# A change to a kernel

A Trainium2 kernel in raw Bass. Each change is traced through the code before it is run; then its result is given, and at the end why.

## The inputs

The reference program's inputs, by name, type and shape:

~~~text
L0_attn_x: float32 [8, 512, 128]
L0_attn_q_proj_weight: float32 [128, 128]
L0_attn_k_proj_weight: float32 [128, 128]
L0_attn_v_proj_weight: float32 [128, 128]
L0_attn_o_proj_weight: float32 [128, 128]
L0_ffn_router_w: float32 [64, 128]
L0_ffn_e_bias: float32 [64]
L0_ffn_Wg: float32 [64, 128, 64]
L0_ffn_Wu: float32 [64, 128, 64]
L0_ffn_Wd: float32 [64, 64, 128]
L0_ffn_SWg: float32 [128, 128]
L0_ffn_SWu: float32 [128, 128]
L0_ffn_SWd: float32 [128, 128]
~~~

## The kernel

This version passes the check below. Parts that the changes do not touch are left out, as marked.

~~~python
import math
from contextlib import ExitStack
import concourse.bass as bass
from concourse import mybir
# ... lines 5 to 11 stand in the diff
P = 128
B, S, D = 8, 512, 128
NH, C = 16, 8
NT = S // P
E, I = 64, 64
PAIRS = E * I // P
SHARED = 0
UNITS = PAIRS + 1
# ... lines 20 to 26 stand in the diff
HG = 4
GROUPS = NH // HG
RING = 8
STACK_PAIRS = NH // 2
# ... lines 31 to 39 stand in the diff
FOUND = 1.0e38
HEAD_COLS = 1280
KB_AT = (0, 512, 1024, 896)
ST_PARTS = ((0,), (1, 3), (2,))
# ... lines 44 to 51 stand in the diff
MOE_EVEN = dict(u=0.6, a=0.25, b=0.85, d=2.9, h=1.6)
MOE_ODD = dict(u=0.65, a=0.15, b=0.7, d=2.95, h=0.9, hi=1.9, lo=2.0)
FINISH = dict(fin=1.95, finT=2.45, ln=(2.45, 2.5, 2.75), finx=3.75)
# ... lines 55 to 74 stand in the diff
    coef_at = tail_at + tail["tk"] + tk_pace * TK_STEPS + tail["coefT"]
    out.append((coef_at, "coefT", 0))
    out += [(max(moe_place("h", UNITS + 2 * j - 3) - UNITS, coef_at) + 0.1, "c", j) for j in range(2)]
    return out
# ... lines 79 to 83 left out
STEADY = attention_places(*STEADY_ARGS, HEAD, GROUP, TAIL)
PACKED = {n: attention_places(*args, PACKED_HEAD, PACKED_GROUP, PACKED_TAIL) for n, args in enumerate(PACKED_ARGS)}
# ... lines 86 to 90 left out
def moe_places():
    out = []
    for u in range(UNITS):
# ... lines 94 to 96 left out
        if u != SHARED:
            out.append((moe_place("h", u), "h", u))
    for j in range(2, PAIRS // 2):
        out.append((moe_place("h", 2 * j - 2) + 0.05, "c", j))
# ... lines 101 to 103 left out
def order(first_step, last_step, batches):
    out = []
    for n in batches:
        for at, kind, i in STEADY:
            if first_step <= math.floor(n + max((at - BEYOND) / UNITS, -2)) <= last_step:
                out.append((n * UNITS + at, kind, n, i))
        if first_step <= n <= last_step:
            out += [(n * UNITS + at, kind, n, i) for at, kind, i in moe_places()]
    return [(kind, n, i) for _, kind, n, i in sorted(out, key=lambda x: x[0])]
def prologue_order():
    here = set(order(-2, -1, range(B)))
    out = [(at, kind, n, i) for n in PACKED for at, kind, i in PACKED[n] if (kind, n, i) in here]
    assert len(out) == len(here)
    out += [(at, "wld", 0, j) for j, at in enumerate(WEIGHT_LOADS)]
    out += [(at, "chunk", 0, j) for j, at in enumerate(WEIGHT_SPLITS)]
    return [(kind, n, i) for _, kind, n, i in sorted(out, key=lambda x: x[0])]
BANK_SM = ("q", "k", "v", "mx", "mT")
BANK_O = ("pv", "ot", "attT", "oproj", "x1T", "router", "coefT", "finT")
LN = ("oproj", "finT")
class Segment:
    def __init__(self, tasks):
        self.tasks = tasks
        self.numbers = {}
        for kinds in (BANK_SM, BANK_O, LN, ("q", "k")) + tuple((k,) for k in {t[0] for t in tasks}):
            here = [t for t in tasks if t[0] in kinds]
            self.numbers[kinds] = {t: n + 1 for n, t in enumerate(here)}
    def nth(self, kinds, task):
        return self.numbers.get(kinds, {}).get(task, 0)
    def last(self, kinds, task):
        here = [t for t in self.tasks[:self.tasks.index(task)] if t[0] in kinds]
        return here[-1] if here else None
    def total(self, kinds):
        return len(self.numbers.get(kinds, {}))
# ... lines 137 to 144 stand in the diff
        def sb(name, shape, dt=F32):
            return ctx.enter_context(nc.sbuf_tensor(name, shape, dt))
        def bank(name):
            return ctx.enter_context(nc.psum_tensor(name, [P, 512], F32))
        def sem(name):
            return ctx.enter_context(nc.semaphore(name))
# ... lines 151 to 154 left out
        sgu_hi, sgu_lo = sb("sgu_hi", [P, 2 * P], F32R), sb("sgu_lo", [P, 2 * P], F32R)
        sd_sb = sb("sd_sb", [P, D])
        wq_sb, wk_sb, wv_sb, wo_sb = (sb(f"w{n}_sb", [P, D]) for n in "qkvo")
# ... lines 158 to 177 stand in the diff
        att = sb("att", [P, NT, D])
        y = sb("y", [P, NT, D])
        stats = sb("stats", [P, NT, 6])
# ... lines 181 to 183 left out
        x1 = sb("x1", [P, 2, NT, D])
        x1T = sb("x1T", [P, S])
# ... lines 186 to 200 left out
        w_sum = sb("w_sum", [P, NT])
        x1_hi, x1_lo = sb("x1_hi", [P, 2, S], F32R), sb("x1_lo", [P, 2, S], F32R)
        hid = sb("hid", [P, 3, S])
# ... lines 204 to 210 stand in the diff
        x_in = sem("x_in")
        xtok_in = sem("xtok_in")
# ... lines 213 to 219 stand in the diff
        maxrows_in = [sem(f"maxrows_in{g}") for g in range(GROUPS)]
        st_full, exp_done = sem("st_full"), sem("exp_done")
        probs_ready = sem("probs_ready")
        var_done, rstd_done, x1_done = sem("var_done"), sem("rstd_done"), sem("x1_done")
        x1hi_done, coef_done = sem("x1hi_done"), sem("coef_done")
        coef_stored = sem("coef_stored")
        c_in = [sem(f"c_in{j}") for j in range(2)]
        g_full, u_full, d_full = sem("g_full"), sem("u_full"), sem("d_full")
        tanh_done, a_done, b_done = sem("tanh_done"), sem("a_done"), sem("b_done")
        h_done = sem("h_done")
        hidhi_done = sem("hidhi_done")
        low_done = sem("low_done")
        acc_free = sem("acc_free")
        out_ready, out_stored = sem("out_ready"), sem("out_stored")
        dve_step = sem("dve_step")
        wq_in, wkv_in = sem("wq_in"), sem("wkv_in")
        w_in = sem("w_in")
        id_in = sem("id_in")
        split_in = [sem(f"split_in{j}") for j in range(5)]
        hi_done = sem("hi_done")
        lo_done = sem("lo_done")
        waiting_free = sem("waiting_free")
        zero_done = sem("zero_done")
        const_done = sem("const_done")
        wide, narrow = E * I // 2, E * I // 4
        waiting = probs[:, :, :].rearrange("p h c -> p (h c)")
        coef_flat = coef_b[:, :, :, :].rearrange("p a j t -> p (a j t)")
        chunks = [(SWgu, sgu_hi[:, :], sgu_lo[:, :], hid[:, 0, 0:2 * P], 0),
                  (Wg[:, 0:wide], wg_hi[:, 0:wide], wg_lo[:, 0:wide], waiting[:, 0:wide], 1),
                  (Wu[:, 0:wide], wu_hi[:, 0:wide], wu_lo[:, 0:wide], waiting[:, wide:2 * wide], 2)]
        for src, hi, lo, parts in ((Wg, wg_hi, wg_lo, (2, 3)), (Wu, wu_hi, wu_lo, (2, 3)), (Wd, wd_hi, wd_lo, (0, 1))):
            for part in parts:
                cols, half = slice(part * narrow, (part + 1) * narrow), part % 2
                chunks.append((src[:, cols], hi[:, cols], lo[:, cols],
                               coef_flat[:, half * narrow:(half + 1) * narrow], 3 + half))
        assert len(chunks) == CHUNKS
        small = [(wo_sb, woT), (rw_sb, rwT), (bias_sb, bias.unsqueeze(0).to_broadcast([P, E])),
                 (sd_sb, SWd), (wd_sb, Wd[:, PAIRS // 2 * D:])]
        block = ctx.enter_context(nc.Block())
        def after(eng, seg, s, kinds, task, per=1):
            n = seg.nth(kinds, task)
            if n:
                eng.wait_ge(s, n * per)
        def bank_free(eng, seg, s, kinds, task, banks=1):
            n = seg.nth(kinds, task) - banks
            if n > 0:
# ... lines 266 to 271 stand in the diff
            return sum(t[0] == "rs" and t[2] % RING_PAIRS == j % RING_PAIRS and (t[1], t[2]) <= (n, j)
                       for t in seg.tasks)
        @block.sync
        def _(sp):
            sp.dma_start(wq_sb[:, :], wqT).then_inc(wq_in, 16)
# ... lines 277 to 283 stand in the diff
                    task = (kind, n, i)
                    par = n % 2
                    if kind == "wld":
                        place = chunks[i][4]
                        if i - 2 >= SPLIT_BY_DVE:
                            sp.wait_ge(lo_done, i - 2 - SPLIT_BY_DVE + 1)
                        sp.dma_start(chunks[i][3], chunks[i][0]).then_inc(split_in[place], 16)
                    if kind == "ld":
                        after(sp, seg, sm_full, BANK_SM, ("v", n - 1, 0))
                        sp.dma_start(xT_sb[:, :], xT[n]).then_inc(x_in, 16)
# ... lines 294 to 299 stand in the diff
                    if kind == "rs" and (n, i) == (0, 1):
                        for dst, src in small:
                            sp.dma_start(dst[:, :], src).then_inc(w_in, 16)
# ... lines 303 to 332 stand in the diff
                    if kind == "c":
                        after(sp, seg, coef_stored, ("coefT",), ("coefT", n, 0), 16)
                        before = ("h", n, 2 * i - 2) if i >= 2 else ("h", n - 1, UNITS - 3 + 2 * i)
                        after(sp, seg, h_done, ("h",), before)
# ... lines 337 to 344 stand in the diff
                pe.matmul(psum[:, :], hi, x1_hi[:, par, :], start=True, stop=False)
                pe.matmul(psum[:, :], hi, x1_lo[:, par, :], start=False, stop=False)
                return pe.matmul(psum[:, :], lo, x1_hi[:, par, :], start=False, stop=True)
            def tasks(seg):
                for kind, n, i in seg.tasks:
                    task = (kind, n, i)
                    par = n % 2
                    if kind in BANK_SM:
                        bank_free(pe, seg, sm_free, BANK_SM, task, banks=2)
                        sm = sm_of(seg, task)
                    if kind in BANK_O:
                        bank_free(pe, seg, ob_free, BANK_O, task)
# ... lines 357 to 360 left out
                    if kind == "pv" and (n, i) == (0, 0):
                        pe.wait_ge(w_in, 16 * len(small))
                    if kind == "mx" and (n, i) == (0, 0):
                        pe.wait_ge(const_done, CONSTS)
                        pe.wait_ge(zero_done, 2)
                    if kind in ("q", "k"):
                        after(pe, seg, x_in, ("ld",), ("ld", n, 0), 16)
                        w = wq_sb if kind == "q" else wk_sb
                        pe.matmul(sm[:, :], w[:, :], xT_sb[:, :], start=True, stop=True).then_inc(sm_full, 1)
                    if kind == "v":
                        for t in range(NT):
                            mm = pe.matmul(sm[:, t * P:(t + 1) * P], xT_sb[:, t * P:(t + 1) * P], wv_sb[:, :],
                                           start=True, stop=True)
                        mm.then_inc(sm_full, 1)
# ... lines 375 to 405 stand in the diff
                        for kb in range(NT):
                            wide = S - kb * P
                            for j in range(HG):
                                c0 = (HG * i + j) * VW
                                mm = pe.matmul(ob[32 * j:32 * j + 32, kb * P:S], v_sb[:, par, kb, c0:c0 + 32],
                                               probs[:, j, KB_AT[kb]:KB_AT[kb] + wide],
                                               start=(kb == 0), stop=(kb == NT - 1))
                        mm.then_inc(ob_full, 1)
                    if kind == "ot" or kind == "attT" or kind == "x1T" or kind == "finT":
                        if kind == "x1T":
                            after(pe, seg, x1_done, ("x1",), ("x1", n, 0))
                        if kind == "finT":
                            after(pe, seg, acc_free, ("fin",), ("fin", n, 0))
                        for t in range(NT):
                            src = {"ot": ev[:, t * P:(t + 1) * P], "attT": att[:, t, :],
                                   "x1T": x1[:, par, t, :], "finT": ev[:, t * P:(t + 1) * P]}[kind]
                            mm = pe.transpose(ob[:, t * P:(t + 1) * P], src, id_sb[:, :])
                        mm.then_inc(ob_full, 1)
                    if kind == "oproj" or kind == "router":
                        lhs, rhs, wide = (ev, wo_sb, D) if kind == "oproj" else (x1T, rw_sb, E)
                        for t in range(NT):
                            mm = pe.matmul(ob[:, t * wide:(t + 1) * wide], lhs[:, t * P:(t + 1) * P], rhs[:, :],
                                           start=True, stop=True)
                        mm.then_inc(ob_full, 1)
                    if kind == "coefT":
                        after(pe, seg, coef_done, ("coefT",), task)
                        for t in range(NT):
                            mm = pe.transpose(ob[0:E, t * P:(t + 1) * P], chosen[:, t, :], id_sb[:, :])
                        mm.then_inc(ob_full, 1)
                    if kind == "g":
# ... lines 436 to 439 left out
                        split_products(pg, hi, lo, par).then_inc(g_full, 1)
                    if kind == "u":
# ... lines 442 to 444 left out
                        split_products(pu, hi, lo, par).then_inc(u_full, 1)
                    if kind == "d":
                        if i == SHARED:
                            after(pe, seg, acc_free, ("fin",), ("fin", n - 1, 0))
                        first, last = i == 0, i == UNITS - 1
# ... lines 450 to 456 left out
                        else:
# ... lines 458 to 462 left out
                            pe.matmul(acc[:, :], w, hid[:, i % 3, :], start=first, stop=last).then_inc(d_full, 1)
            tasks(ALL)
        @block.scalar
        def _(act):
            def tasks(seg):
                for kind, n, i in seg.tasks:
                    task = (kind, n, i)
                    par = n % 2
                    if kind == "chunk":
                        _, hi, _, place, at = chunks[i]
                        act.wait_ge(split_in[at], 16 * sum(c[4] == at for c in chunks[:i + 1]))
                        act.activation(hi, place, ACT.Copy).then_inc(hi_done, 1)
                    if kind in ("q", "k"):
                        after(act, seg, sm_full, BANK_SM, task)
                        after(act, seg, parts_stored, ("q", "k"), ("k", n - 1, 0), 16 * PARTS)
                        act.activation(qk_parts[:, kind == "k", 0, :], sm_of(seg, task)[:, :], ACT.Copy)\
                            .then_inc(part1_done, 1)
                    if kind == "st":
                        h, part = divmod(i, 3)
                        after(act, seg, st_full, ("st",), task)
                        if (n, i) == (0, 0):
                            act.wait_ge(waiting_free, SPLIT_BY_DVE)
                        if part == 0 and h % HG == 0:
                            before = ("pv", n, h // HG - 1) if h else ("pv", n - 1, GROUPS - 1)
# ... lines 487 to 493 stand in the diff
                        act.activation(ev[:, :], ob[:, :], ACT.Copy).then_inc(ob_free, 1)
                    if kind == "x1T":
                        after(act, seg, ob_full, BANK_O, task)
# ... lines 497 to 499 left out
                        act.activation(x1_hi[:, par, :], ob[:, :], ACT.Copy).then_inc(x1hi_done, 1)
# ... lines 501 to 507 left out
                    if kind == "g":
                        after(act, seg, g_full, ("g",), task)
                        before = (n, i - 3) if i >= 3 else (n - 1, UNITS + i - 3)
                        if split_down(before[1]):
                            after(act, seg, low_done, ("lo",), ("lo", *before))
                        else:
                            after(act, seg, d_full, ("d",), ("d", *before))
                        act.activation(hid[:, i % 3, :], pg[:, :], ACT.Tanh, scale=0.5).then_inc(tanh_done, 1)
                    if kind == "hi":
                        after(act, seg, h_done, ("h",), ("h", n, i))
                        before = seg.last(("hi",), task)
                        if before:
                            after(act, seg, d_full, ("d",), ("d", *before[1:]))
                        act.activation(hid_hi[:, :], hid[:, i % 3, :], ACT.Copy).then_inc(hidhi_done, 1)
                    if kind == "fin":
                        after(act, seg, d_full, ("d",), ("d", n, UNITS - 1))
                        after(act, seg, ob_full, BANK_O, seg.last(("ot", "oproj", "finT"), task))
                        act.activation(ev[:, :], acc[:, :], ACT.Copy).then_inc(acc_free, 1)
# ... lines 526 to 536 stand in the diff
                    if kind == "chunk" and i >= SPLIT_BY_DVE:
# ... lines 538 to 556 stand in the diff
                        for diagonal in (blocks[:, 0:5:4, :], blocks[:, 7:9, :]):
                            ins = pool.affine_select(out=diagonal, in_=diagonal, compare_op=ALU.is_ge, fill=0.0,
                                                     base=0, pattern=[[0, 2], [1, P]], channel_multiplier=-1)
# ... lines 560 to 564 left out
                    if kind == "h":
                        after(pool, seg, b_done, ("b",), ("b", n, i))
                        half, j = divmod(i - 1, 2)
                        many = sum(t[0] == "c" and (t[1], t[2]) <= (n, half) and t[2] % 2 == half % 2
                                   for t in seg.tasks)
                        if many and seg.nth(("c",), ("c", n, half)):
                            pool.wait_ge(c_in[half % 2], 16 * many)
                        pool.tensor_tensor(hid[:, i % 3, :], hid[:, i % 3, :], coef_b[:, half % 2, j, :], ALU.mult)\
                            .then_inc(h_done, 1)
                    if kind == "lo":
                        after(pool, seg, hidhi_done, ("hi",), ("hi", n, i))
                        pool.tensor_tensor(hid_lo[:, :], hid[:, i % 3, :], hid_hi[:, :].bitcast(F32),
                                           ALU.subtract).then_inc(low_done, 1)
            tasks(ALL)
        @block.vector
        def _(dve):
            steps = [0]
            last_of = {}
            def done(ins, chain):
                steps[0] += 1
                ins.then_inc(dve_step, 1)
                last_of[chain] = steps[0]
# ... lines 587 to 593 stand in the diff
            def add_residual(seg, task, x_in):
                after(dve, seg, ob_full, BANK_O, task)
                dve.tensor_tensor(y[:, :, :].rearrange("p t d -> p (t d)"), ob[:, :],
                                  x_in.rearrange("p t d -> p (t d)"), ALU.add).then_inc(ob_free, 1)
            def norm_step(seg, i, task):
                if i == 0:
# ... lines 600 to 602 left out
                    done(last, "ln")
                elif i == 1:
                    ready("ln")
                    for t in range(NT):
                        last = dve.bn_aggr(mv[:, t, :], stats[:, t, :])
                    done(last, "ln")
                else:
                    ready("ln")
                    dve.tensor_scalar(var_eps[:, :], mv[:, :, 1], EPS, None, ALU.add).then_inc(var_done, 1)
            def normalise(seg, task, dst, s):
                after(dve, seg, rstd_done, LN, task)
                for t in range(NT):
                    last = dve.tensor_scalar(dst[:, t, :], y[:, t, :], mv[:, t, 0:1], rstd[:, t:t + 1],
                                             ALU.subtract, ALU.mult)
# ... lines 617 to 633 left out
            def routing_step(i):
# ... lines 635 to 637 left out
                elif i == 1:
                    last = dve.tensor_tensor(sfc[:, :].rearrange("p (t e) -> p t e", t=NT), th[:, :, :],
                                             bias_sb[:, :].unsqueeze(1).to_broadcast([P, NT, E]), ALU.add)
                elif i == 2:
                    dve.tensor_tensor(pair_hi[:, :], *pairs_of(sfc, NT * E), ALU.max)
                    last = dve.tensor_tensor(pair_lo[:, :], *pairs_of(sfc, NT * E), ALU.min)
# ... lines 644 to 651 left out
                elif i == 7:
                    last = dve.tensor_tensor(gs[:, :, 0:NG], pair_hi[:, 0:NT * NG].rearrange("p (t g) -> p t g", t=NT),
# ... lines 654 to 662 left out
                elif i == 12:
                    last = dve.tensor_tensor(sfc_groups, sfc_groups, g_mask[:, :, :].rearrange("p t g -> p (t g)")
# ... lines 665 to 670 left out
                elif i == 15:
                    last = dve.scalar_tensor_tensor(chosen[:, :, :], chosen[:, :, :], FOUND, th[:, :, :],
                                                    ALU.is_ge, ALU.mult)
                elif i == 16:
                    last = dve.reduce_sum(w_sum[:, :], chosen[:, :, :], AX_X)
                elif i == 17:
                    last = dve.tensor_scalar(w_sum[:, :], w_sum[:, :], 1e-20, None, ALU.add)
                elif i == 18:
                    last = dve.reciprocal(w_sum[:, :], w_sum[:, :])
                else:
                    dve.scalar_tensor_tensor(chosen[:, :, :], chosen[:, :, :], 0.5 * ROUTE_SCALE,
                                             w_sum[:, :].unsqueeze(2).to_broadcast([P, NT, E]),
                                             ALU.mult, ALU.mult).then_inc(coef_done, 1)
                    return
                done(last, "tk")
            def tasks(seg):
                steps[0] = 0
                last_of.clear()
                for kind, n, i in seg.tasks:
                    task = (kind, n, i)
                    par = n % 2
                    if kind == "chunk" and i < SPLIT_BY_DVE:
                        _, hi, lo, place, _ = chunks[i]
                        dve.wait_ge(hi_done, i + 1)
# ... lines 695 to 715 stand in the diff
                            ones = v_sb[:, half, :, 0:NH * VW].rearrange("p t (h e) -> p t h e", e=VW)[:, :, :, C]
                            last = dve.memset(ones, 1.0)
                        last.then_inc(const_done, 1)
                    if kind == "v":
                        after(dve, seg, sm_full, BANK_SM, task)
                        after(dve, seg, ob_full, BANK_O, ("pv", n - 2, GROUPS - 1))
                        dst = v_sb[:, par, :, 0:NH * VW].rearrange("p t (h e) -> p t h e", e=VW)[:, :, :, 0:C]
                        dve.tensor_copy(dst, sm_of(seg, task)[:, :].rearrange("p (t h c) -> p t h c", t=NT, c=C))\
                            .then_inc(sm_free, 1)
                    if kind == "mx":
                        h, part = divmod(i, 3)
                        after(dve, seg, sm_full, BANK_SM, task)
                        col = 0
                        for qb in MX_PARTS[part]:
                            wide = (qb + 1) * P
                            last = dve.tensor_tensor_reduce(
# ... lines 732 to 763 stand in the diff
                        o = ob[:, :].rearrange("p (t j e) -> p t j e", j=HG, e=32)
                        done(dve.reciprocal(rden[:, :, :], o[:, :, :, C]), "on")
                    if kind == "on":
                        ready("on")
                        o = ob[:, :].rearrange("p (t j e) -> p t j e", j=HG, e=32)
                        dst = att[:, :, i * HG * C:(i + 1) * HG * C].rearrange("p t (j c) -> p t j c", c=C)
# ... lines 770 to 776 stand in the diff
                    if kind == "x1":
                        normalise(seg, ("oproj", n, 0), x1[:, par], x1_done)
                    if kind == "x1T":
                        after(dve, seg, x1hi_done, ("x1T",), task)
                        dve.tensor_tensor(x1_lo[:, par, :], ob[:, :], x1_hi[:, par, :].bitcast(F32),
                                          ALU.subtract).then_inc(ob_free, 1)
                    if kind == "tk":
                        if i == 0:
                            after(dve, seg, ob_free, BANK_O, ("router", n, 0))
                        else:
                            ready("tk")
                        routing_step(i)
                    if kind == "a":
                        after(dve, seg, tanh_done, ("g",), ("g", n, i))
                        dve.scalar_tensor_tensor(hid[:, i % 3, :], hid[:, i % 3, :], 1.0, pg[:, :],
                                                 ALU.add, ALU.mult).then_inc(a_done, 1)
                    if kind == "b":
                        after(dve, seg, a_done, ("a",), ("a", n, i))
                        after(dve, seg, u_full, ("u",), ("u", n, i))
                        if i == SHARED:
                            ins = dve.scalar_tensor_tensor(hid[:, i % 3, :], hid[:, i % 3, :], 0.5, pu[:, :],
                                                           ALU.mult, ALU.mult)
                        else:
                            ins = dve.tensor_tensor(hid[:, i % 3, :], hid[:, i % 3, :], pu[:, :], ALU.mult)
                        ins.then_inc(b_done, 1)
# ... lines 802 to 808 stand in the diff
    import numpy as np
    import concourse.bacc as bacc
    from concourse.bass_utils import run_bass_kernel_spmd
    a = {k.removeprefix("L0_attn_").removeprefix("L0_ffn_"): np.asarray(v) for k, v in inputs.items()}
    quads = {k: a[k].reshape(E // 4, 2, 2, *a[k].shape[1:]) for k in ("Wg", "Wu", "Wd")}
    arrays = {
        "x": a["x"].reshape(B * S, D),
        "xT": a["x"].transpose(0, 2, 1),
        **{f"w{n}T": a[f"{n}_proj_weight"].reshape(NH, C, D).transpose(1, 0, 2).reshape(D, D).T for n in "qk"},
# ... lines 818 to 822 left out
        "SWgu": np.concatenate([a["SWg"], a["SWu"]], axis=1), "SWd": a["SWd"],
        "ident": np.eye(P, dtype=np.float32),
        "causal": np.where(np.arange(S)[None, :] > np.arange(P)[:, None] + S - P, -BIG, 0.0).astype(np.float32),
# ... lines 826 to 828 left out
    aps = {k: nc.dram_tensor(f"in_{k}", v.shape, mybir.dt.from_np(v.dtype), kind="ExternalInput").ap()
           for k, v in arrays.items()}
    out = nc.dram_tensor("out_0", (B * S, D), F32, kind="ExternalOutput").ap()
# ... lines 832 to 834 left out
~~~

## The check

Each version is built for the chip and then run in the instruction-level simulator with its race detector on. The run must end, and the outputs must be finite and agree with the reference within bounds. A version can fail by a data race, a semaphore race, a deadlock, NaN or inf, wrong values, a read of memory that it has not written, or a refusal by the build. The simulator fills memory that was never written with NaN and refuses most reads of bytes that still belong to an earlier tile.

## Change 1, to the kernel above

~~~diff
--- before.py
+++ after.py
@@ -5,7 +5,6 @@
 F32 = mybir.dt.float32
 F32R = mybir.dt.float32r
 BF16 = mybir.dt.bfloat16
-U32 = mybir.dt.uint32
 ALU = mybir.AluOpType
 ACT = mybir.ActivationFunctionType
 AX_X = mybir.AxisListType.X
@@ -20,7 +19,7 @@
 NG = 8
 GE = E // NG
 TK_STEPS = 20
-CONSTS = 5
+CONSTS = 3
 TOPG = 4
 ROUTE_SCALE = 2.5
 EPS = 1e-5
@@ -31,9 +30,10 @@
 RING_PAIRS = RING // 2
 SPLIT_BY_DVE = 3
 CHUNKS = 9
-PARTS = 3
+PARTS = 2
 QK_ROWS = PARTS * PARTS * C
-STACK = 96
+ROWS = QK_ROWS + PARTS
+TILE = 64
 VW = C + 1
 VPAD = NH * VW + 32 - VW
 BIG = 3.0e38
@@ -44,8 +44,8 @@
 MX_PARTS = ((0, 1), (2,), (3,))
 HEAD = dict(mx=(0.1, 0.43, 0.75), st=(0.15, 0.25, 0.7), mask=0.82)
 PACKED_HEAD = dict(mx=(0.1, 0.28, 0.75), st=(0.2, 0.2, 0.6), mask=0.92)
-GROUP = dict(mn=(-0.22, -0.15, 0.02, 0.14), mT=0.42, pv=0.05, ot=0.67, on=0.99)
-PACKED_GROUP = dict(mn=(-0.22, -0.2, -0.13, 0.19), mT=0.42, pv=0.1, ot=0.57, on=1.19)
+GROUP = dict(mn=(-0.22, 0.02), mT=0.42, pv=0.05, ot=0.67, on=0.99)
+PACKED_GROUP = dict(mn=(-0.2, 0.0), mT=0.42, pv=0.1, ot=0.57, on=1.19)
 TAIL = dict(attT=0.45, oproj=1.1, ln=(1.25, 1.25, 1.35), x1=2.25, x1T=3.15, router=4.15, tk=4.15, coefT=0.6)
 PACKED_TAIL = dict(attT=0.9, oproj=0.9, ln=(1.7, 1.7, 1.8), x1=2.7, x1T=3.7, router=4.15, tk=4.15,
                    coefT=0.8)
@@ -55,20 +55,22 @@
 def attention_places(max_at, st_at, pace, proj_at, stack_at, tail_at, tk_pace, head, group, tail):
     out = [(proj_at - 3.4, "ld", 0), (proj_at, "q", 0), (proj_at + 1, "k", 0), (proj_at + 2, "v", 0),
            (tail_at - 4, "ldtok", 0)]
-    for step in range(2):
-        out += [(proj_at + 0.5 + 0.4 * step, "qsplit", step), (proj_at + 1.5 + 0.4 * step, "ksplit", step)]
+    out += [(proj_at + 0.5, "qlo", 0), (proj_at + 1.5, "klo", 0)]
     for g in range(GROUPS):
         last = HG * (g + 1) * pace
         out += [(max_at + last + group["mT"] * pace, "mT", g)]
         out += [(st_at + last + group[kind] * pace, kind, g) for kind in ("pv", "ot", "on")]
-        out += [(max_at + last + off * pace, "mn", 4 * g + step) for step, off in enumerate(group["mn"])]
+        out += [(max_at + last + off * pace, "mn", 2 * g + step) for step, off in enumerate(group["mn"])]
     for j in range(STACK_PAIRS):
         at = stack_at[j] if j < RING_PAIRS else st_at + 2 * (j - RING_PAIRS + 1) * pace + stack_at[RING_PAIRS]
         out.append((at, "rs", j))
     for h in range(NH):
-        out += [(max_at + (h + off) * pace, "mx", 3 * h + part) for part, off in enumerate(head["mx"])]
-        out += [(st_at + (h + off) * pace, "st", 3 * h + part) for part, off in enumerate(head["st"])]
-        out.append((st_at + (h + head["mask"]) * pace, "mask", h))
+        first, second = h - h % 2, h % 2
+        out += [(max_at + (first + 2 * off) * pace + 1e-6 * second, "mx", 3 * h + part)
+                for part, off in enumerate(head["mx"])]
+        out += [(st_at + (first + 2 * off) * pace + 1e-6 * second, "st", 3 * h + part)
+                for part, off in enumerate(head["st"])]
+        out.append((st_at + (first + 2 * head["mask"] + 0.15 * second) * pace, "mask", h))
     out += [(tail_at + tail[kind], kind, 0) for kind in ("attT", "oproj", "x1", "x1T", "router")]
     out += [(tail_at + at, "ln", step) for step, at in enumerate(tail["ln"])]
     out += [(tail_at + tail["tk"] + tk_pace * step, "tk", step) for step in range(TK_STEPS)]
@@ -137,8 +139,8 @@
 def build(nc, x, xT, wqT, wkT, wvT, woT, rwT, bias, Wg, Wu, Wd, SWgu, SWd, ident, causal, out):
     x_tok = x.rearrange("(b t p) d -> b p t d", t=NT, p=P)
     out_tok = out.rearrange("(b t p) d -> b p t d", t=NT, p=P)
-    q_rows_dram = nc.dram_tensor("q_rows_dram", [2, PARTS, PARTS, C, NH, S], BF16).ap()
-    k_rows_dram = nc.dram_tensor("k_rows_dram", [2, PARTS, PARTS, C, NH, S], BF16).ap()
+    q_rows_dram = nc.dram_tensor("q_rows_dram", [2, PARTS, PARTS, C, NH, S], F32).ap()
+    k_rows_dram = nc.dram_tensor("k_rows_dram", [2, PARTS, PARTS, C, NH, S], F32).ap()
     coef_dram = nc.dram_tensor("coef_dram", [2, E, S], F32).ap()
     ALL = Segment(prologue_order() + order(0, B - 1, range(B)))
     with ExitStack() as ctx:
@@ -158,20 +160,17 @@
         rw_sb = sb("rw_sb", [P, E])
         bias_sb = sb("bias_sb", [P, E])
         id_sb = sb("id_sb", [P, P])
-        id_bf = sb("id_bf", [P, P], BF16)
         causal_sb = sb("causal_sb", [P, S], BF16)
         half_power = sb("half_power", [P, NT])
         xT_sb = sb("xT_sb", [P, S])
-        qk_parts = sb("qk_parts", [P, 2, PARTS, S], BF16)
-        rest = sb("rest", [P, S])
-        q_stack = sb("q_stack", [STACK, RING, S], BF16)
-        k_stack = sb("k_stack", [STACK, RING, S], BF16)
+        qk_parts = sb("qk_parts", [P, 2, PARTS, S], F32R)
+        q_stack = sb("q_stack", [P, RING_PAIRS, S], F32R)
+        k_stack = sb("k_stack", [P, RING_PAIRS, S], F32R)
         v_sb = sb("v_sb", [P, 2, NT, VPAD])
         max_out = sb("max_out", [P, 2, S], BF16)
-        row_max = sb("row_max", [P, 2, HG, NT])
-        max_rest = sb("max_rest", [P, HG * NT])
-        max_parts = sb("max_parts", [P, PARTS, HG * NT], BF16)
-        max_rows = sb("max_rows", [PARTS * HG * NT, P], BF16)
+        row_max = sb("row_max", [P, 2, 2, HG // 2, NT])
+        max_parts = sb("max_parts", [P, 2, PARTS, HG // 2 * NT])
+        max_rows = sb("max_rows", [PARTS * HG * NT, P], F32R)
         probs = sb("probs", [P, HG, HEAD_COLS])
         ev = sb("ev", [P, S])
         rden = sb("rden", [P, NT, HG])
@@ -204,7 +203,6 @@
         hid_hi, hid_lo = sb("hid_hi", [P, S], F32R), sb("hid_lo", [P, S], F32R)
         coef_b = sb("coef_b", [P, 2, 2, S])
         out_sb = sb("out_sb", [P, NT, D])
-        rows_at = sb("rows_at", [P, B * NT], U32)
         acc, pg, pu, ob = bank("acc"), bank("pg"), bank("pu"), bank("ob")
         sm_bank = bank("sm0"), bank("sm1")
         st_bank = bank("st0"), bank("st1")
@@ -213,7 +211,6 @@
         sm_full, sm_free = sem("sm_full"), sem("sm_free")
         ob_full, ob_free = sem("ob_full"), sem("ob_free")
         part1_done = sem("part1_done")
-        parts_done = sem("parts_done")
         parts_stored = sem("parts_stored")
         stacked = [sem(f"stacked{j}") for j in range(RING_PAIRS)]
         maxparts_done = sem("maxparts_done")
@@ -266,6 +263,8 @@
                 eng.wait_ge(s, n)
         def sm_of(seg, task):
             return sm_bank[seg.nth(BANK_SM, task) % 2]
+        def st_of(seg, task):
+            return st_bank[seg.nth(("st",), task) % 2]
         def group_nth(seg, kind, n, g):
             return sum(t[0] == kind and t[2] == g and t[1] <= n for t in seg.tasks)
         def ring_nth(seg, n, j):
@@ -277,7 +276,7 @@
             def store_part(kind, par, p):
                 dst = q_rows_dram[par, p] if kind == "q" else k_rows_dram[par, :, p]
                 sp.dma_start(dst.rearrange("o c h t -> (c h) o t"),
-                             qk_parts[:, kind == "k", p, :].unsqueeze(1).to_broadcast([P, PARTS, S]))\
+                             qk_parts[:, kind == "k", p, :].bitcast(F32).unsqueeze(1).to_broadcast([P, PARTS, S]))\
                     .then_inc(parts_stored, 16)
             def tasks(seg):
                 for kind, n, i in seg.tasks:
@@ -294,6 +293,10 @@
                         if n == 0:
                             sp.dma_start(wk_sb[:, :], wkT).then_inc(wkv_in, 16)
                             sp.dma_start(wv_sb[:, :], wvT).then_inc(wkv_in, 16)
+                    if kind == "ldtok":
+                        after(sp, seg, x1_done, ("x1",), seg.last(("x1",), task))
+                        after(sp, seg, out_ready, ("finx",), seg.last(("finx",), task))
+                        sp.dma_start(y[:, :, :], x_tok[n]).then_inc(xtok_in, 16)
                     if kind == "q" and n == 0:
                         sp.dma_start(id_sb[:, :], ident).then_inc(id_in, 16)
                         sp.dma_start(hid[:, 1, :], causal).then_inc(id_in, 16)
@@ -303,30 +306,32 @@
                     if kind in ("q", "k"):
                         for j in range(STACK_PAIRS - RING_PAIRS, STACK_PAIRS):
                             if seg.nth(("rs",), ("rs", n - 2, j)):
-                                sp.wait_ge(stacked[j % RING_PAIRS], 16 * 2 * ring_nth(seg, n - 2, j))
+                                sp.wait_ge(stacked[j % RING_PAIRS], 16 * 4 * ring_nth(seg, n - 2, j))
                         after(sp, seg, part1_done, ("q", "k"), task)
                         store_part(kind, par, 0)
-                    if kind in ("qsplit", "ksplit") and i == 1:
-                        after(sp, seg, parts_done, ("q", "k"), (kind[0], n, 0))
-                        for p in range(1, PARTS):
-                            store_part(kind[0], par, p)
+                    if kind in ("qlo", "klo"):
+                        after(sp, seg, sm_free, BANK_SM, (kind[0], n, 0))
+                        store_part(kind[0], par, 1)
                     if kind == "rs" and (n, i) == (0, 0):
                         sp.wait_ge(zero_done, 2)
-                        sp.wait_ge(const_done, 1)
                     if kind == "rs":
                         after(sp, seg, parts_stored, ("q", "k"), ("k", n, 0), 16 * PARTS)
                         before = (n, i - RING_PAIRS) if i >= RING_PAIRS else (n - 1, i + STACK_PAIRS - RING_PAIRS)
                         after(sp, seg, st_full, ("st",), ("st", before[0], 3 * 2 * (before[1] + 1) - 1))
-                        hs, j = slice(2 * i, 2 * i + 2), i % RING_PAIRS
-                        for stack, dram in ((q_stack, q_rows_dram), (k_stack, k_rows_dram)):
-                            sp.dma_start(stack[0:QK_ROWS, 2 * j:2 * j + 2, :],
-                                         dram[par, :, :, :, hs].rearrange("a b c h t -> (a b c) h t"))\
-                                .then_inc(stacked[j], 16)
+                        j = i % RING_PAIRS
+                        for half in range(2):
+                            for stack, dram in ((q_stack, q_rows_dram), (k_stack, k_rows_dram)):
+                                sp.dma_start(stack[TILE * half:TILE * half + QK_ROWS, j, :].bitcast(F32),
+                                             dram[par, :, :, :, 2 * i + half].rearrange("a b c t -> (a b c) t"))\
+                                    .then_inc(stacked[j], 16)
                     if kind == "mT":
                         after(sp, seg, sm_free, BANK_SM, (kind, n, i))
-                        dst = q_stack[QK_ROWS:QK_ROWS + PARTS, HG * i % RING:HG * i % RING + HG, :]
-                        sp.dma_start(dst.rearrange("p h (t q) -> p (h t) q", q=P), max_rows[:, :])\
-                            .then_inc(maxrows_in[i], 16)
+                        j = HG // 2 * i % RING_PAIRS
+                        for half in range(2):
+                            dst = q_stack[TILE * half + QK_ROWS:TILE * half + ROWS, j:j + HG // 2, :].bitcast(F32)
+                            many = PARTS * HG // 2 * NT
+                            sp.dma_start(dst.rearrange("p h (t q) -> p (h t) q", q=P),
+                                         max_rows[half * many:(half + 1) * many, :].bitcast(F32)).then_inc(maxrows_in[i], 16)
                     if kind == "coefT":
                         after(sp, seg, ob_free, BANK_O, task)
                         sp.dma_start(coef_dram[par], coef_T[:, :]).then_inc(coef_stored, 16)
@@ -337,8 +342,11 @@
                         src = coef_dram[par, 4 * i:4 * i + 4].rearrange("(e j) t -> e (j t)", e=2)
                         sp.dma_start(coef_b[:, i % 2, :, :].rearrange("p j t -> p (j t)"),
                                      src.unsqueeze(0).to_broadcast([I, 2, 2 * S])).then_inc(c_in[i % 2], 16)
+                    if kind == "finx":
+                        after(sp, seg, out_ready, ("finx",), (kind, n, i))
+                        sp.dma_start(out_tok[n], out_sb[:, :, :]).then_inc(out_stored, 16)
             tasks(ALL)
-            sp.wait_ge(out_stored, 16 * NT * B)
+            sp.wait_ge(out_stored, 16 * B)
         @block.tensor
         def _(pe):
             def split_products(psum, hi, lo, par):
@@ -375,31 +383,44 @@
                     if kind == "mx":
                         h, part = divmod(i, 3)
                         if i % (3 * 2) == 0 and seg.nth(("rs",), ("rs", n, h // 2)):
-                            pe.wait_ge(stacked[h // 2 % RING_PAIRS], 16 * 2 * ring_nth(seg, n, h // 2))
-                        col = 0
-                        for qb in MX_PARTS[part]:
-                            wide = (qb + 1) * P
-                            mm = pe.matmul(sm[:, col:col + wide], q_stack[0:QK_ROWS, h % RING, qb * P:(qb + 1) * P],
-                                           k_stack[0:QK_ROWS, h % RING, 0:wide], start=True, stop=True)
-                            col += wide
-                        mm.then_inc(sm_full, 1)
+                            pe.wait_ge(stacked[h // 2 % RING_PAIRS], 16 * 4 * ring_nth(seg, n, h // 2))
+                        if h % 2 == 0:
+                            other = ("mx", n, i + 3)
+                            bank_free(pe, seg, sm_free, BANK_SM, other, banks=2)
+                            col, j = 0, h // 2 % RING_PAIRS
+                            for qb in MX_PARTS[part]:
+                                wide = (qb + 1) * P
+                                for half, psum in enumerate((sm, sm_of(seg, other))):
+                                    at = TILE * half
+                                    mm = pe.matmul(psum[:, col:col + wide],
+                                                   q_stack[at:at + QK_ROWS, j, qb * P:(qb + 1) * P],
+                                                   k_stack[at:at + QK_ROWS, j, 0:wide], start=True, stop=True)
+                                    if qb == MX_PARTS[part][-1]:
+                                        mm.then_inc(sm_full, 1)
+                                col += wide
                     if kind == "mT":
                         after(pe, seg, maxparts_done, ("mT",), task)
-                        pe.transpose(sm[0:PARTS * HG * NT, 0:P // 2].bitcast(BF16),
-                                     max_parts[:, :, :].rearrange("p a b -> p (a b)"), id_bf[:, :])\
+                        pe.transpose(sm[0:PARTS * HG * NT, 0:P],
+                                     max_parts[:, :, :, :].rearrange("p a b c -> p (a b c)"), id_sb[:, :])\
                             .then_inc(sm_full, 1)
                     if kind == "st":
                         h, part = divmod(i, 3)
                         if i % (3 * HG) == 0 and seg.nth(("mT",), ("mT", n, h // HG)):
-                            pe.wait_ge(maxrows_in[h // HG], 16 * group_nth(seg, "mT", n, h // HG))
-                        bank_free(pe, seg, exp_done, ("st",), task, banks=2)
-                        col = 0
-                        for kb in ST_PARTS[part]:
-                            wide = S - kb * P
-                            mm = pe.matmul(st_bank[i % 2][:, col:col + wide], k_stack[:, h % RING, kb * P:(kb + 1) * P],
-                                           q_stack[:, h % RING, kb * P:S], start=True, stop=True)
-                            col += wide
-                        mm.then_inc(st_full, 1)
+                            pe.wait_ge(maxrows_in[h // HG], 16 * 2 * group_nth(seg, "mT", n, h // HG))
+                        if h % 2 == 0:
+                            other = ("st", n, i + 3)
+                            bank_free(pe, seg, exp_done, ("st",), other, banks=2)
+                            col, j = 0, h // 2 % RING_PAIRS
+                            for kb in ST_PARTS[part]:
+                                wide = S - kb * P
+                                for half, psum in enumerate((st_of(seg, task), st_of(seg, other))):
+                                    at = TILE * half
+                                    mm = pe.matmul(psum[:, col:col + wide],
+                                                   k_stack[at:at + ROWS, j, kb * P:(kb + 1) * P],
+                                                   q_stack[at:at + ROWS, j, kb * P:S], start=True, stop=True)
+                                    if kb == ST_PARTS[part][-1]:
+                                        mm.then_inc(st_full, 1)
+                                col += wide
                     if kind == "pv":
                         after(pe, seg, probs_ready, ("mask",), ("mask", n, HG * i + HG - 1))
                         after(pe, seg, sm_free, BANK_SM, ("v", n, 0))
@@ -487,7 +508,7 @@
                             after(act, seg, ob_full, BANK_O, before)
                         wide = sum(S - kb * P for kb in ST_PARTS[part])
                         at = KB_AT[ST_PARTS[part][0]]
-                        act.activation(probs[:, h % HG, at:at + wide], st_bank[i % 2][:, 0:wide], ACT.Exp,
+                        act.activation(probs[:, h % HG, at:at + wide], st_of(seg, task)[:, 0:wide], ACT.Exp,
                                        scale=C ** -0.5).then_inc(exp_done, 1)
                     if kind in ("pv", "attT"):
                         after(act, seg, ob_full, BANK_O, task)
@@ -526,11 +547,11 @@
             tasks(ALL)
         @block.gpsimd
         def _(pool):
-            pool.memset(k_stack[64:STACK, :, :], 1.0).then_inc(zero_done, 1)
+            for half in range(2):
+                ones = pool.memset(k_stack[TILE * half + QK_ROWS:TILE * half + ROWS, :, :].bitcast(F32), 1.0)
+            ones.then_inc(zero_done, 1)
             pool.wait_ge(zero_done, 1)
             pool.memset(v_sb[:, :, :, :], 0.0).then_inc(zero_done, 1)
-            pool.iota(rows_at[:, :], [[P, B * NT]], base=0, channel_multiplier=1).then_inc(zero_done, 1)
-            pool.wait_ge(zero_done, 3)
             def tasks(seg):
                 for kind, n, i in seg.tasks:
                     task = (kind, n, i)
@@ -538,19 +559,6 @@
                         _, hi, lo, place, _ = chunks[i]
                         pool.wait_ge(hi_done, i + 1)
                         pool.tensor_tensor(lo, place, hi.bitcast(F32), ALU.subtract).then_inc(lo_done, 1)
-                    if kind == "ldtok":
-                        after(pool, seg, x1_done, ("x1",), seg.last(("x1",), task))
-                        after(pool, seg, out_ready, ("finx",), seg.last(("finx",), task))
-                        for t in range(NT):
-                            at = bass.IndirectOffsetOnAxis(ap=rows_at[:, n * NT + t:n * NT + t + 1], axis=0)
-                            pool.indirect_dma_start(out=y[:, t, :], out_offset=None, in_=x, in_offset=at)\
-                                .then_inc(xtok_in, 16)
-                    if kind == "finx":
-                        after(pool, seg, out_ready, ("finx",), task)
-                        for t in range(NT):
-                            at = bass.IndirectOffsetOnAxis(ap=rows_at[:, n * NT + t:n * NT + t + 1], axis=0)
-                            pool.indirect_dma_start(out=out, out_offset=at, in_=out_sb[:, t, :], in_offset=None)\
-                                .then_inc(out_stored, 16)
                     if kind == "mask":
                         after(pool, seg, exp_done, ("st",), ("st", n, 3 * i + 2))
                         blocks = probs[:, i % HG, :].rearrange("p (a b) -> p a b", b=P)
@@ -587,7 +595,6 @@
             def ready(chain):
                 if chain in last_of:
                     dve.wait_ge(dve_step, last_of[chain])
-            dve.memset(q_stack[64:STACK, :, :], 0.0).then_inc(const_done, 1)
             dve.memset(half_power[:, :], -0.5).then_inc(const_done, 1)
             dve.memset(gs[:, :, NG:NG + TOPG], -BIG)
             dve.memset(g_keep[:, :, TOPG:8], -BIG)
@@ -695,21 +702,11 @@
                         dve.tensor_tensor(lo, place, hi.bitcast(F32), ALU.subtract).then_inc(waiting_free, 1)
                     if kind in ("q", "k"):
                         after(dve, seg, part1_done, ("q", "k"), task)
-                        bank_free(dve, seg, parts_done, ("q", "k"), task)
-                        dve.tensor_tensor(rest[:, :], sm_of(seg, task)[:, :], qk_parts[:, kind == "k", 0, :],
+                        parts = qk_parts[:, kind == "k"]
+                        dve.tensor_tensor(parts[:, 1, :], sm_of(seg, task)[:, :], parts[:, 0, :].bitcast(F32),
                                           ALU.subtract).then_inc(sm_free, 1)
-                    if kind in ("qsplit", "ksplit"):
-                        parts = qk_parts[:, kind == "ksplit"]
-                        if i == 0:
-                            after(dve, seg, sm_free, BANK_SM, (kind[0], n, 0))
-                            done(dve.tensor_copy(parts[:, 1, :], rest[:, :]), kind)
-                        else:
-                            ready(kind)
-                            dve.tensor_tensor(parts[:, 2, :], rest[:, :], parts[:, 1, :], ALU.subtract)\
-                                .then_inc(parts_done, 1)
                     if kind == "v" and n == 0:
                         dve.wait_ge(id_in, 32)
-                        dve.tensor_copy(id_bf[:, :], id_sb[:, :]).then_inc(const_done, 1)
                         dve.tensor_copy(causal_sb[:, :], hid[:, 1, :]).then_inc(const_done, 1)
                         dve.wait_ge(zero_done, 2)
                         for half in range(2):
@@ -732,32 +729,26 @@
                                 out=max_out[:, seg.nth(BANK_SM, task) % 2, col:col + wide],
                                 in0=sm_of(seg, task)[:, col:col + wide], in1=causal_sb[:, S - wide:S],
                                 scale=1.0, scalar=-BIG, op0=ALU.add, op1=ALU.max,
-                                accum_out=row_max[:, h // HG % 2, h % HG, qb:qb + 1])
+                                accum_out=row_max[:, h // HG % 2, h % 2, h % HG // 2, qb:qb + 1])
                             col += wide
                         last.then_inc(sm_free, 1)
                     if kind == "mn":
-                        g, step = divmod(i, 4)
-                        rm = row_max[:, g % 2, :, :].rearrange("p h t -> p (h t)")
+                        g, step = divmod(i, 2)
+                        rm = row_max[:, g % 2, :, :, :].rearrange("p a h t -> p a (h t)")
                         if step == 0:
                             after(dve, seg, sm_free, BANK_SM, ("mx", n, 3 * (HG * g + HG) - 1))
-                            done(dve.tensor_scalar(max_parts[:, 0, :], rm, -1.0, None, ALU.mult), "mn")
-                        elif step == 1:
-                            ready("mn")
-                            done(dve.scalar_tensor_tensor(max_rest[:, :], rm, -1.0, max_parts[:, 0, :],
-                                                          ALU.mult, ALU.subtract), "mn")
-                        elif step == 2:
-                            ready("mn")
-                            done(dve.tensor_copy(max_parts[:, 1, :], max_rest[:, :]), "mn")
+                            done(dve.tensor_scalar(max_parts[:, :, 0, :].bitcast(F32R), rm, -1.0, None, ALU.mult),
+                                 "mn")
                         else:
                             ready("mn")
-                            dve.tensor_tensor(max_parts[:, 2, :], max_rest[:, :], max_parts[:, 1, :],
-                                              ALU.subtract).then_inc(maxparts_done, 1)
+                            dve.scalar_tensor_tensor(max_parts[:, :, 1, :], rm, -1.0, max_parts[:, :, 0, :],
+                                                     ALU.mult, ALU.subtract).then_inc(maxparts_done, 1)
                     if kind == "mT":
                         after(dve, seg, sm_full, BANK_SM, task)
                         before = ("mT", n, i - 1) if i else ("mT", n - 1, GROUPS - 1)
                         if seg.nth(("mT",), before):
-                            dve.wait_ge(maxrows_in[before[2]], 16 * group_nth(seg, *before))
-                        dve.tensor_copy(max_rows[:, :], sm_of(seg, task)[0:PARTS * HG * NT, 0:P // 2].bitcast(BF16))\
+                            dve.wait_ge(maxrows_in[before[2]], 16 * 2 * group_nth(seg, *before))
+                        dve.tensor_copy(max_rows[:, :], sm_of(seg, task)[0:PARTS * HG * NT, 0:P])\
                             .then_inc(sm_free, 1)
                     if kind == "ot":
                         after(dve, seg, ob_full, BANK_O, task)
@@ -770,7 +761,7 @@
                         dve.tensor_tensor(dst, o[:, :, :, 0:C], rden[:, :, :].unsqueeze(3)
                                           .to_broadcast([P, NT, HG, C]), ALU.mult).then_inc(ob_free, 1)
                     if kind == "oproj":
-                        after(dve, seg, xtok_in, ("ldtok",), ("ldtok", n, 0), 16 * NT)
+                        after(dve, seg, xtok_in, ("ldtok",), ("ldtok", n, 0), 16)
                         add_residual(seg, task, y[:, :, :])
                     if kind == "ln":
                         norm_step(seg, i % 3, ("oproj" if i < 3 else "finT", n, 0))
@@ -802,7 +793,7 @@
                     if kind == "finT":
                         add_residual(seg, task, x1[:, par])
                     if kind == "finx":
-                        after(dve, seg, out_stored, ("finx",), ("finx", n - 1, 0), 16 * NT)
+                        after(dve, seg, out_stored, ("finx",), ("finx", n - 1, 0), 16)
                         normalise(seg, ("finT", n, 0), out_sb, out_ready)
             tasks(ALL)
 def kernel(**inputs):
~~~

### Trace

1. The diff, in order.
 - Header: U32 goes, CONSTS 5→3, PARTS 3→2, QK_ROWS=2*2*8=32, ROWS=34, TILE=64.
 - Places: `mn` has two steps, `qlo`/`klo` replace the splits, `mx`/`st` are placed in head pairs 1e-6 apart, `mask` is moved.
 - DRAM row tensors become F32. `q_stack`, `k_stack`, `qk_parts`, `max_rows` become F32R; `rest`, `id_bf`, `max_rest`, `rows_at`, `parts_done` go; `st_of` is new.
 - SP: `ldtok`, `finx` arrive; `qlo`/`klo` stores, four `rs` DMAs, two `mT` DMAs.
 - PE: `mx`, `st` issue both heads at even h; `mT` transposes F32.
 - ACT: `st_of`. Pool: two memsets, iota and indirect DMAs removed.
 - DVE: q_stack memset and splits removed, lo parts, `row_max` index, two-step `mn`, new counts for xtok_in and out_stored.

2. Constants. Does const_done reach 3? `half_power` gives 1, `causal_sb` 1, the last `ones` memset 1. The two removed increments are the q_stack memset and `id_bf`, so 5-2=3. SP's removed `const_done` wait guarded only that memset. `id_sb`, now read by the mT transpose, is loaded under id_in; DVE waits 32 there before its last two const increments, and PE waits const_done at mx (0,0). Closed.

3. Space. Each stack was 8*512*2=8192 bytes and is 4*512*4=8192. `qk_parts` goes 6144→8192, `rest` frees 2048, and `id_bf` and `rows_at` free more. No net growth.

4. Pool start. `for half in range(2)` memsets k_stack[32:34] and [96:98]; only the second increments zero_done. Is the first covered? The Trainium skill's GPSIMD page gives completion over all eight cores, idle ones included; each core finishes its first share before its second. The increment therefore covers both. The v_sb memset makes 2, matching every remaining wait of 2; the wait for 3 left with the iota.

5. q/k parts. ACT waits `parts_stored` for k of n-1, at 16*2 per task: for n=1 that is 2*32=64, exactly four DMAs. DVE waits part1_done, so its write of parts[:,1] also follows those stores. SP `qlo` waits sm_free of that q, incremented by the lo subtraction itself. DRAM reuse at parity n is held by the `stacked` wait in the SP q task, and the lo store follows it on SP. The subtraction has one PSUM and one SBUF input, which is allowed.

6. `rs`. DMAs: two halves times two stacks, 64 per rs; both waiting sites use 16*4. dram[par,:,:,:,h] has rows a*16+b*8+c, 32 rows. q stores part p at a and k at b, so row products cover all four hi/lo pairs. Slot j=i%4: i=0→0, 5→1, 7→3. Reuse waits for st 6p+5, the odd head's part 2, the last of pair p in order. The place formula for late rs is 2(j-3) past st_at plus its offset; that st is now at 2(j-4)+1.4 rather than 1.7 in HEAD, hence earlier.

7. PE `mx` pairs. Does `sm_of(seg, other)` differ from `sm`? Placed 1e-6 later, ("mx",n,i+3) is the next BANK_SM number, so parities differ. Head 0 part 0: qb 0 writes columns 0:128 of each bank, qb 1 128:384, one increment for each bank after qb 1. bank_free for `other` waits sm_free up to the task just before the even one, an earlier task, so it cannot be circular. The odd task issues nothing. K=32 at partitions 0 and 64 gives different row tiles; the skill's PSUM page forbids concurrent row tiles in one bank, and these write separate banks. Earlier bank users with other tiles are held by sm_free, which follows their full result. The unseen place arguments could only disturb adjacency by falling within 1e-6; that is not assumed.

8. `st` pairs. Numbers m and m+1 take separate banks. exp_done is awaited to m-1, releasing both. Rows 0:34 and 64:98 have their data rows from rs, k ones from the memset, and q rows 32:34 and 96:98 from mT DMAs. Rows 34:64 are not read. ACT processes (0,0),(1,0),(0,1)... with `st_of` the same. The pv wait sits at h%4==0 part 0, first in the group.

9. Masks. HEAD puts them at 1.64 and 1.79 after st part 2 at 1.4; packed 1.84 and 1.99 after 1.2. For heads 2,3 packed ends at 3.99, before pv at 4.1; next group's st is at 4.4. The order holds at both settings.

10. Maxima. row_max [g%2, h%2, h%4//2, qb] flattens per half into 8 columns; mn step 0 waits the last mx, at 3.5 against mn's 3.78 or 3.8. max_parts is (half, part, 8): 32 columns transposed into 32 rows of 128. Each half DMA takes 16 rows, part then head then tile, into two partitions times two pair slots times 512. j=2g%4: 0,2,0,2. Both waiters expect 32 per group. Could the DMA overwrite rows still read by an older st? mx of this group waited for rs, which waited for that st's completion. Next mn writes max_parts after DVE's mT, which waited for the transpose.

11. SP blocking. Does finx or ldtok on SP create a cycle? ldtok waits earlier x1 and finx tasks. finx waits DVE's same task, whose waits are on earlier work; out_stored for n-1 comes from an earlier SP task. Waits all point back in the shared order. Shapes [P,NT,D] match x_tok and out_tok. xtok_in is 16 per load, and the end value is 16*8=128.

12. Operand form. Is F32R with `bitcast(F32)` DMA legal? Per the skill's DMA page, casting needs GpSimd, and a float32r destination counts as a cast; the bitcast makes both sides F32 on SP. Values stored were rounded as F32R by ACT or DVE, and 1.0 is exact. A builder rule on the producer of F32R operands is not stated in the Trainium skill; it remains the residual doubt. Transpose input, identity and PSUM output are all F32.

13. Weighing. No printed line leaves an access unordered or a count short. The riskiest new access is the paired matmul into the second bank, closed by `bank_free(pe, seg, sm_free, BANK_SM, other, banks=2)` and its exp_done twin. Forecast: the version should pass, with a build refusal over F32R operands as the main alternative.

Verdict before the run: it passes the check (chance of passing: 77 in 100).

### Result

The version deadlocked.

~~~text
DeadlockException: Deadlock detected!
simulate(): machine quiescent with 41 timeline(s) still parked — deadlock:
  core 0 I-110: parked on SemWait { wait: SyncWait { sync_type: semaphore, id: 117, ant_name: Some("st_full"), wait_mode: sem_ge_imm, wait_value: Some(6), wait_reg: None }, receive_overhead_ns: 0 }
  core 0 I-11124: parked on SemWait { wait: SyncWait { sync_type: semaphore, id: 102, ant_name: Some("sm_full"), wait_mode: sem_ge_imm, wait_value: Some(21), wait_reg: None }, receive_overhead_ns: 7 }
  core 0 I-1184: parked on SemWait { wait: SyncWait { sync_type: semaphore, id: 118, ant_name: Some("exp_done"), wait_mode: sem_ge_imm, wait_value: Some(1), wait_reg: None }, receive_overhead_ns: 29 }
[cut]
~~~

## Trying a fix

The message is cut; `I-1184` waits for `exp_done` 1. `PACKED_HEAD` has `st=(0.2, 0.2, 0.6)`, so parts 0 and 1 tie. Change 1 adds only 1e-6 for the odd head, so the sort gives `st` i=0, 1, 3, 4: heads 0, 0, 1, 1. Task i=3 is number 3. At i=0 the PE calls `bank_free` for `other`, i=3, and waits for 3-2=1, before its first `st` matmul. The exp that would supply it waits for that matmul. `st_full` 6 fits the SP's `rs` 4; `sm_full` 21 is likely a DVE `mx` wait behind the stopped PE. Numbers 1 and 3 would also share a bank. A repair can make the heads of each part adjacent in the shared order; separating the places does so for every engine. The other `st` and `mx` tuples have distinct offsets.

~~~diff
--- before.py
+++ after.py
@@ -44,5 +44,5 @@
 MX_PARTS = ((0, 1), (2,), (3,))
 HEAD = dict(mx=(0.1, 0.43, 0.75), st=(0.15, 0.25, 0.7), mask=0.82)
-PACKED_HEAD = dict(mx=(0.1, 0.28, 0.75), st=(0.2, 0.2, 0.6), mask=0.92)
+PACKED_HEAD = dict(mx=(0.1, 0.28, 0.75), st=(0.2, 0.25, 0.6), mask=0.92)
 GROUP = dict(mn=(-0.22, 0.02), mT=0.42, pv=0.05, ot=0.67, on=0.99)
 PACKED_GROUP = dict(mn=(-0.2, 0.0), mT=0.42, pv=0.1, ot=0.57, on=1.19)
~~~

The packed `st` places become 0.4, 0.5 and 1.2 per pair, so the order is i=0, 3, 1, 4, 2, 5. Every `other` is the next number, takes the second bank and waits only on earlier exps. Masks and `pv` keep their places after part 2, and no count or buffer size moves. The risk is a race or another blocked wait later in the run that the early deadlock hid, or a place collision in the arguments left out. Chance of passing: 84 in 100.

The patched version passed the check.

The run confirms that the new order ends without deadlock, race or wrong value in the simulator; the patched version was not run on a chip. The patch cures the fault and adds no wait. It gives up only the packed place of `st` part 1, now 0.5 instead of 0.4 times `pace`. Both formulas with `1e-6 * second`, for `mx` and for `st`, still leave a tie open to any later table with two equal offsets.

## Why change 1 failed

The deciding rule is that a wait on PE may not need an increment that depends on a later matmul of PE itself. It follows from the code: PE issues its instructions in program order, and ACT's Exp waits for `st_full`.

Before the change each `st` task issued its own matmuls and called `bank_free` with its own number, so the wait could reach only exps of earlier tasks, whatever the places.

A chip would hang too (not run): the hang page of the Trainium skill lists unsatisfiable semaphore waits as a cause.

The trace in hindsight. Step 8 went wrong: "Numbers m and m+1 take separate banks. exp_done is awaited to m-1". It assumed that the two heads' tasks are adjacent, and listed ACT's order as "(0,0),(1,0),(0,1)", without sorting the packed places.

Step 7 tested the adjacency of `mx` alone, where no printed offsets tie, and for other trouble looked to the unprinted place arguments. The same test on the printed `st` tuples would have shown the tie. Step 11's "Waits all point back in the shared order" fits the SP waits that it traced, but not PE's `st` wait on `other`. Step 13 named the `exp_done` twin as closing the risk; it is the wait that hangs.

The F32R doubt of step 12 did not stop the build, and the patched version keeps those operands.

To carry over. When one task issues work for a partner task and waits by the partner's number, sort the real places for every timing table, ties included, and confirm that the number waited for is lower than the task's own. With `banks=2` a later partner must therefore come directly next.
